# A change to a kernel

A Trainium2 kernel in raw Bass. Each change is traced through the code before it is run; then its result is given, and at the end why.

## The inputs

From the reference program:

~~~python
kernel_name = 'mk_gps_d1_gnn_r8_c06a70'
~~~

The reference program's inputs, by name, type and shape:

~~~text
x: float32 [6250, 512]
src: int32 [100000]
dst: int32 [100000]
L0_gnn_W_src: float32 [512, 512]
L0_gnn_b_src: float32 [512]
L0_gnn_W_dst: float32 [512, 512]
L0_gnn_b_dst: float32 [512]
L0_gnn_W_val: float32 [512, 512]
L0_gnn_b_val: float32 [512]
L0_gnn_attn_l: float32 [8, 64]
L0_gnn_attn_r: float32 [8, 64]
L0_mix_W_qkv: float32 [512, 1536]
L0_mix_random_matrix: float32 [64, 32]
L0_mix_W_out: float32 [512, 512]
L0_mix_b_out: float32 [512]
L0_ffn_Wr: float32 [512, 8]
L0_ffn_W1: float32 [8, 512, 256]
L0_ffn_W2: float32 [8, 256, 512]
~~~

## The kernel

This version passes the check below. Parts that the changes do not touch are left out, as marked.

~~~python
from contextlib import ExitStack
import numpy as np
import concourse.bass as bass
from concourse import mybir
F32 = mybir.dt.float32
F32R = mybir.dt.float32r
I32 = mybir.dt.int32
U16 = mybir.dt.uint16
BF16 = mybir.dt.bfloat16
ALU = mybir.AluOpType
ACT = mybir.ActivationFunctionType
AX = mybir.AxisListType
ENGINE = mybir.EngineType
P = 128
N, D, E = 6250, 512, 100000
H, HF = 8, 64
HD = 32
X, XF = 8, 256
KC = D // P
NT = -(-N // P)
NP = NT * P
U = 16
ET = -(-E // (P * U)) * U
EP = ET * P
ST = ET + NT - 1
NCH = ST // U
KB = -(-ET // P)
TB = -(-ST // P)
HS = ST // 2
BIG = 1.0e30
ROUND = 1.5 * 2.0 ** 23
NEG_SLOPE = 0.2
LN_EPS = 1e-5
V = 4
DH = D + H
SETUP_DMAS, WEIGHT_DMAS, EXPERT_DMAS = 9, 7, 7
RG = 7
NG = NT // RG
TOP = 2
CAP = NP
XT = (TOP * NP - X) // P + X
SPARE = 8
# ... lines 43 to 48 stand in the diff
    "acc_shut", "bk_mm", "blr_set", "c_half", "c_out", "chunk_in0", "chunk_in1", "dlt", "dst_out",
    "dummy_set", "e_gelu", "e_hhi", "e_hmm", "e_ht", "e_htp", "e_lin", "e_out", "e_sub", "e_tp", "e_xhi",
    "e_xt", "e_ymm", "ends_in", "ends_out", "er_mm", "er_split", "ev_tp", "experts_in", "fac_in", "fl_mm",
    "fold_mm", "fold_out", "fold_v", "g_in", "g_mm", "g_out", "g_zero", "hot_t", "jn_den", "jn_m", "jn_x",
    "lg_mm", "lg_tp", "lg_xt", "lk_done", "lk_mm", "local_out", "m_in", "m_tp", "mx_b", "mx_mm", "mx_n1",
    "mx_n2", "mx_norm", "mx_out", "mx_q0", "mx_q1", "mx_q2", "mx_q3", "mx_qn", "mx_st0", "mx_st1", "mx_st2",
    "mx_st3", "p_exp", "p_row", "p_set", "pj_kexp", "pj_kf", "pj_kmin", "pj_ks", "pj_kv", "pj_q", "pj_qf",
    "pj_st0", "pj_st1", "pj_tp", "pj_tt", "pj_v", "pj_vout", "pj_x0", "pj_x1", "pj_x2", "pj_x3", "pj_xhi",
    "pj_xn", "pj_xt", "prep_link", "pw_hi", "pw_lo", "qf_st0", "qf_st1", "r_exp", "r_sum", "r_zeroed",
    "rb_mm", "rescaled", "rows_in0", "rows_in1", "rt_exp", "rt_link", "rt_mask", "rt_pos", "rt_rank",
    "rt_sub", "sc_mm", "sc_out", "sel_in", "sel_mm", "setup_in", "st_agg", "st_eps", "st_inv", "st_seen",
    "start_mm", "step_idx", "step_mm", "step_pv", "tab_begun", "tab_cols", "tab_mm", "tab_rows", "tables_in",
    "tabs_ready", "tabs_ready2", "tok_put", "v_set", "w_hi", "w_lo", "weights_in", "wo_in", "xn_st0",
    "xn_st1", "xn_st2", "xn_st3", "y_slots")
def quarter(j, n=NT, u=4):
    return 16 * ((n - 1 - j) // u + 1)
def chained(first, count, *users):
    done, table = count, {}
    for name, n in users:
        table[name] = (first, done)
        done += n
    return table
REUSED = {
# ... lines 72 to 77 left out
    **chained("rows_in0", 16 * U * NCH // 2, ("cy_in0", 0)),
    **chained("rows_in1", 16 * U * NCH // 2, ("cy_in1", 0)),
# ... lines 80 to 82 left out
    **chained("tables_in", 32, ("tok_cleared", 16), ("ey_st3", 0)),
    **chained("mx_n1", NT, ("act_step", ST)),
    **chained("p_row", 3, ("tok_zero", 1)),
    **chained("st_seen", NT, ("jn_bn", NT)),
    **chained("st_agg", NT, ("jn_ag", NT)),
    **chained("st_eps", NT, ("jn_eps", NT)),
    **chained("st_inv", NT, ("jn_inv", NT)),
    **chained("pj_xn", NT, ("jn_xn", NT)),
}
def turns(eng, body, n=NT, u=2, peeled=1, left=0):
    for t in range(u * peeled):
        body(t, t % u, t // u)
    with eng.Fori(peeled, n // u - left) as i:
        for j in range(u):
# ... lines 97 to 110 stand in the diff
def room_of(eng, d):
    return eng.snap((d & 1) * (2 * D), min_val=0, max_val=2 * D)
def next_tile(eng, d, turn):
    return eng.snap((d + turn).with_bounds(min_val=0, max_val=NT - 1))
def wait_past(eng, sem, t, lag):
    if not isinstance(t, int) or t >= lag:
        eng.wait_ge(sem, t + (1 - lag))
def not_last(t, n=NT):
    return not (isinstance(t, int) and t == n - 1)
def later(t, lag):
    return not isinstance(t, int) or t >= lag
def gps_layer(nc, x, src_rows, dst_rows, dst_last, w_src, b_src, w_dst, b_dst, w_val, b_val, attn_l,
              attn_r, w_qk_t, w_v, r_mat, w_out, b_out, w_r, w_1, w_2, out):
    v_table = nc.dram_tensor("v_table", (NP, DH), F32, kind="Internal").ap()
# ... lines 125 to 133 left out
    def rows(dram, t):
        return dram[bass.ds(t * P, P), :]
    with ExitStack() as ctx:
# ... lines 137 to 141 left out
        col_no = sb("col_no", [P, P])
# ... lines 143 to 158 left out
        chunk_conn = sb("chunk_conn", [H, NCH])
        chunk_dst = sb("chunk_dst", [H, NCH])
# ... lines 161 to 164 left out
        r_all = sb("r_all", [P, H])
# ... lines 166 to 170 left out
        diag = sb("diag", [H, H])
        hot_first = sb("hot_first", [H, P])
        ARENA = 45400
        with nc.sbuf_tensor("arena", [P, ARENA], F32) as arena:
# ... lines 175 to 196 left out
        def at(off, *shape, dt=None):
            n = int(np.prod(shape))
            assert off + n <= ARENA, (off, shape)
            v = arena[:, off:off + n]
            if dt is not None:
                v = v.bitcast(dt)
            if len(shape) == 2:
                v = v.rearrange("p (a b) -> p a b", a=shape[0])
            elif len(shape) == 3:
                v = v.rearrange("p (a b c) -> p a b c", a=shape[0], b=shape[1])
            return v
# ... lines 208 to 226 left out
        first_tab = at(o, NCH // 2 + 1, dt=U16); o += NCH // 2 + 1
        turn_tab = at(o, NCH // 2 + 1, dt=U16); o += NCH // 2 + 1
# ... lines 229 to 258 left out
        s_wqt = at(o, 8, D); o += 8 * D
        s_al = at(o, D); o += D
        s_ar = at(o, D); o += D
        s_bs = at(o, D); o += D
        s_bd = at(o, D); o += D
        assert o <= 26448, o
        o = b_end
        g_mat = at(o, 2, D); o += 2 * D
        ks_diag = at(o, 2, P); o += 2 * P
        qf = at(o, 4, 2, P); o += 8 * P
        xm = at(o, 4, D); o += 4 * D
        norm = [at(o + i * 2 * P, 2 * P) for i in range(2)]; o += 4 * P
        qn = [at(o + i * 2 * P, 2, P) for i in range(2)]; o += 4 * P
# ... lines 272 to 278 stand in the diff
        pen = at(o, 2, P + 1); o += 2 * (P + 1)
        assert o <= 26448, o
        o = b_end
        e_buf = at(o, U, H); o += U * H
        t_fwd = at(o, P); o += P
        t_full = at(o, P); o += P
        m_t = at(o, P); o += P
        acc_kept = at(o, 2, HALF); o += DH
        e_flat = e_buf.rearrange("p s h -> p (s h)")
        e_halves = e_buf.rearrange("p s (i h) -> p s i h", i=2)
        wr = at(wr_at, KC, X)
        w1 = at(w1_at, KC, X * XF)
        w2 = at(w2_at, 2, X * D)
# ... lines 292 to 316 left out
        first = sb("first", [P, 2, RG])
# ... lines 318 to 320 left out
        gates = sb("gates", [P, NT, TOP])
        slot_of = sb("slot_of", [P, NT, TOP], I32)
        e_tiles = sb("e_tiles", [P, X])
        e_cum = sb("e_cum", [P, X])
        e_past = sb("e_past", [P, X])
        e_cols = sb("e_cols", [P, 6])
        x_tab = sb("x_tab", [1, P], U16)
        row_tab = sb("row_tab", [1, P], U16)
        e_idx = sb("e_idx", [P, 8], I32)
        e_start = sb("e_start", [P, X - 1])
        e_shift = sb("e_shift", [P, X - 1])
        er_flat = er_parts.rearrange("p t i h -> p (t i h)")
        er_all_flat = er_all.rearrange("p t h -> p (t h)")
# ... lines 334 to 340 stand in the diff
            if name not in sems:
                sems[name] = sem(name)
            return sems[name]
        for name in SEMAPHORES:
            s(name)
        block = ctx.enter_context(nc.Block())
        def apart(eng, sem_, value):
            if not isinstance(value, int):
                value = eng.to_reg(value)
                eng.wait_ge(s("p_set"), 1)
            eng.wait_ge(sem_, value)
        def past(name, value):
            return s(name), value + REUSED.get(name, (name, 0))[1]
        def by_chunk(w):
            return w.rearrange("(c p) n -> p c n", p=P)
        def bcast(row_ap):
            return row_ap.broadcast_to([P, row_ap.shape[-1]])
# ... lines 358 to 361 left out
        def looked_up(engine, table, t, n, top):
            return nc.values_load_multi_w_load_instructions(
                table[0:1, bass.ds(t, n)], engines=(engine,), min_val=0, max_val=top,
                skip_runtime_bounds_check_because="the tables count edge tiles and node tiles, whatever dst holds")[1]
        def chunk_places(engine, c, n):
            return list(zip(looked_up(engine, first_tab, c, n, NT - 1), looked_up(engine, turn_tab, c, n, 2 ** U - 1)))
        @block.sync
        def _(sp):
            for dst, src in ((dst_f.bitcast(I32), dst_rows.rearrange("(b p) e -> p b e", p=P)),
                             (src_f.bitcast(I32), src_rows.rearrange("(b p) e -> p b e", p=P)),
                             (s_last[0:NT - 1, :].bitcast(I32), dst_last.broadcast_to([NT - 1, ET])),
# ... lines 373 to 375 left out
            def proj(t, j, r):
                wait_past(sp, s("pj_kv"), t, 4)
                sp.dma_start(xs[:, j, :], rows(x, t)).then_inc(s(f"pj_x{j}"), 16)
                if later(t, 3):
                    v_store(t - 3, (j - 3) % 2)
                if later(t, 4):
# ... lines 382 to 403 left out
            def mix(t, j, r):
                if later(t, 4):
# ... lines 406 to 408 left out
                if later(t, 3):
# ... lines 410 to 415 left out
            def tile_store(d, j):
                end, = looked_up(ENGINE.SP, tile_tab, d + 1, 1, past("act_step", ST)[1])
# ... lines 418 to 422 left out
            sp.wait_ge(s("step_mm"), ST)
            sp.wait_ge(s("step_idx"), NCH + 1)
# ... lines 425 to 460 left out
            def experts(t, j, r):
                wait_past(sp, s("e_tp"), t, 8)
                row_, = looked_up(ENGINE.SP, row_tab, t, 1, ROWS - P)
                sp.dma_start(e_idx[:, j:j + 1], token_of[bass.ds(row_, P), :]).then_inc(s(f"ei_in{j}"), 16)
                if later(t, 8):
# ... lines 466 to 484 left out
        def _(pool):
# ... lines 486 to 492 left out
            pool.iota(col_no[:], [[1, P]], base=0, channel_multiplier=0, **kw).then_inc(s("p_set"), 1)
# ... lines 494 to 509 left out
            def deviation(t, slot, r):
                apart(pool, s("st_agg"), t + 1)
                pool.tensor_scalar(ag2[:, slot, 1:2], ag2[:, slot, 1:2], LN_EPS, None, ALU.add).then_inc(s("st_eps"), 1)
                pool.wait_ge(s("st_eps"), t + 1)
                pool.tensor_tensor(ag2[:, slot, 1:2], ag2[:, slot, 1:2], power[:], ALU.pow).then_inc(s("st_inv"), 1)
            turns(pool, deviation)
            pool.wait_ge(s("pj_st0"), 16 * (NT // 2 + 1))
            pool.wait_ge(s("pj_st1"), 16 * (NT // 2))
            pool.wait_ge(s("ends_out"), 1)
            pool.wait_ge(s("g_out"), 2)
            pool.wait_ge(s("local_out"), 2)
            pool.wait_ge(s("tables_in"), 32)
            def look_up(c, j):
                pool.tensor_copy(idx[:, j, :], ends_src[:, bass.ds(c * U, U)]).then_inc(s("step_idx"), 1)
            def values(c, j, r):
                wait_past(pool, s("e_lin"), c, 3)
# ... lines 526 to 533 stand in the diff
            look_up(0, 0)
            turns(pool, values, NCH, 4)
            pool.wait_ge(s("step_pv"), ST)
            pool.wait_ge(*past("act_step", ST))
            pool.wait_ge(*past("fin_st", 16 * NT))
            pool.memset(no_token, 0).then_inc(s("tok_zero"), 1)
            pool.wait_ge(*past("tok_cleared", 16))
            def put_tokens(t):
                pool.wait_ge(s("rt_pos"), t // RG + 1)
                for k in range(TOP):
                    pool.indirect_dma_start(token_of, bass.IndirectOffsetOnAxis(ap=slot_of[:, t, k:k + 1], axis=0),
                                            token_no[:, t:t + 1], None).then_inc(s("tok_put"), 16)
            LAG = RG + 4
            for t in range(NT):
# ... lines 548 to 560 left out
            def fetch(t, j, r):
                apart(pool, *past(f"ei_in{j}", r * 16 + 16))
                if later(t, 4):
                    apart(pool, s("e_tp"), t - 3)
                pool.indirect_dma_start(xg[:, j % 4, :], None, xn_table,
                                        bass.IndirectOffsetOnAxis(ap=e_idx[:, j:j + 1], axis=0)).then_inc(s(f"eg_in{j % 4}"), 16)
# ... lines 567 to 570 left out
            for t in range(NT):
# ... lines 572 to 574 left out
                for k in range(TOP):
                    pool.indirect_dma_start(cy[:, j * TOP + k, :], None, y_table,
                                            bass.IndirectOffsetOnAxis(ap=slot_of[:, t, k:k + 1], axis=0)).then_inc(s(f"cy_in{j}"), 16)
        @block.scalar
        def _(act):
# ... lines 580 to 600 left out
            def keep_q(t, slot, r):
                act.wait_ge(s("pj_kv"), t + 1)
                if later(t, 2):
                    act.wait_ge(s(f"qf_st{slot}"), r * 16)
                act.activation(q_out[:, slot, :], bank[5][:, 0:2 * P], ACT.Copy).then_inc(s("pj_qf"), 1)
            def proj(t, slot, r):
                if later(t, 1):
# ... lines 608 to 628 left out
            def chunk_in(c, b):
                act.dma_start(locals_[:, b, :], local_table[bass.ds(c * U, U), :].rearrange("s e -> (s e)").unsqueeze(0)
                              .broadcast_to([P, U * P])).then_inc(s(f"chunk_in{b}"), 16)
                act.dma_start(pen[:, b, :], pen_table[bass.ds(c * U, U), :].unsqueeze(1).broadcast_to([U, H, P + 1]))\
                    .then_inc(s(f"chunk_in{b}"), 16)
            def factor(c):
                act.wait_ge(s("dlt"), c + 1)
                act.activation(factor_h[:], factor_h[:], ACT.Exp).then_inc(s("r_exp"), 1)
            def weights(c, b):
                act.wait_ge(s("e_sub"), c + 1)
                act.activation(score_cols(b), score_cols(b), ACT.Exp).then_inc(s("p_exp"), 1)
            def snapshot(t, room):
                if later(t, 1):
                    act.wait_ge(*past("act_step", t))
                act.wait_ge(s("step_mm"), t + 2)
                act.activation(halves(fin[:, bass.ds(room, DH)], HALF), halves(ps[:, bass.ds(room, 2 * D)], D)[:, :, 0:HALF],
# ... lines 645 to 668 stand in the diff
            def weights_hi(c):
                hi, w = (w1_hi[c], w1[:, c, :]) if c < KC else (w2_hi[c - KC], w2[:, c - KC, :])
                for i in range(1 + c // KC):
                    cols = slice(i * X * XF, (i + 1) * X * XF)
                    act.activation(hi[:, cols], w[:, cols], ACT.Copy).then_inc(s("w_hi"), 1)
            def group_exp(g):
                act.wait_ge(s("rt_sub"), g + 1)
                act.activation(pr[:], pr[:], ACT.Exp).then_inc(s("rt_exp"), 1)
            def divided(t):
                j = t % 4
                act.wait_ge(s("jn_den"), 2 * t + 2)
                for h in range(H):
                    cols = slice(h // 4 * HALF + h % 4 * HF, h // 4 * HALF + h % 4 * HF + HF)
# ... lines 682 to 703 left out
            def expert(t, slot, r):
# ... lines 705 to 707 left out
                if not (isinstance(t, int) and t == XT - 1):
# ... lines 709 to 716 left out
        def _(dve):
            dve.wait_ge(s("p_set"), 15)
            dve.tensor_scalar(tri[:], col_no[:], p_no[:], None, ALU.is_gt)
            dve.tensor_copy(sel_t[:].rearrange("h (s i) -> h s i", s=U), ident[0:H, 0:H].unsqueeze(1).broadcast_to([H, U, H]))
            dve.tensor_reduce(sel_h[:], ident[:].rearrange("p (s h) -> p h s", s=U), AX.X, ALU.add)
            dve.tensor_reduce(mask_s[:], ident[:].rearrange("p (s h) -> p s h", s=U), AX.X, ALU.add)
            dve.tensor_copy(sel_ends[:, 0, :], ident[:, 0:1].broadcast_to([P, H]))
            dve.tensor_copy(sel_ends[:, 1, :], ident[:, P - 1:P].broadcast_to([P, H]))
            dve.tensor_scalar(taken[:], col_no[:, 0:X], float(CAP), None, ALU.mult).then_inc(s("rt_link"), 1)
# ... lines 726 to 735 left out
            step_of(dve.tensor_reduce(small[0:R_, 0:1], s_last[0:R_, :], AX.X, ALU.add))
# ... lines 737 to 741 left out
            for w, a, b, lo in ((s_w, s_al, s_bs, 0), (s_w2, s_ar, s_bd, H)):
# ... lines 743 to 746 left out
                dve.tensor_reduce(wlr[:, :, lo:lo + H], s_tmp.rearrange("p c (h f) -> p c h f", f=HF), AX.X, ALU.add)\
# ... lines 748 to 753 left out
                dve.tensor_reduce(blr[:, lo:lo + H], s_tmp[:, 0, :].rearrange("p (h f) -> p h f", f=HF), AX.X, ALU.add)\
# ... lines 755 to 819 left out
            power_row, bits = odd[:, 0:U], odd[:, U:U + NCH]
# ... lines 821 to 824 left out
            step_of(dve.tensor_tensor(in_chunks[1], in_chunks[0], power_row.unsqueeze(1).broadcast_to([1, NCH, U]), ALU.mult))
            step_of(dve.tensor_reduce(bits, in_chunks[1], AX.X, ALU.add))
            dve.tensor_copy(turn_tab[0:1, 0:NCH], bits)
            dve.memset(turn_tab[0:1, NCH:NCH + 2], 0)
            dve.tensor_copy(first_tab[0:1, 0:NCH], d_r[:, 0:ST:U])
            dve.memset(first_tab[0:1, NCH:NCH + 2], 0)
# ... lines 831 to 840 left out
            def stats(t, j, r):
# ... lines 842 to 844 left out
                apart(dve, s("st_seen"), t + 1)
# ... lines 846 to 866 left out
            def proj(t, j, r):
                slot = j % 2
                if later(t, 1):
# ... lines 870 to 872 left out
                if not isinstance(t, int) or t < NT - 2:
                    stats(t + 2, (j + 2) % 4, (r if j < 2 else r + 1))
                if later(t, 1):
                    features(t - 1)
                dve.wait_ge(s("sc_mm"), t + 1)
                if later(t, 2):
                    dve.wait_ge(s(f"pj_st{slot}"), ((r * 2 + 1) if j >= 2 else r * 2) * 16)
                parts = bank[7][:, 0:4 * H].rearrange("p (i n) -> p n i", i=2)
                dve.tensor_reduce(halves(vs[:, slot, :], HALF)[:, :, D // 2:], parts[:, 0:H, :].rearrange("p (a h) i -> p a h i", a=2),
                                  AX.X, ALU.add)
                dve.tensor_reduce(er_all_flat[:, bass.ds(t * H, H)], parts[:, H:2 * H, :], AX.X, ALU.add).then_inc(s("sc_out"), 1)
                dve.wait_ge(s("pj_v"), t + 1)
                dve.tensor_tensor(halves(vs[:, slot, :], HALF)[:, :, 0:D // 2], halves(bank[2], D // 2), halves(bv_all, D // 2), ALU.add)\
                    .then_inc(s("pj_vout"), 1)
                if later(t, 1):
# ... lines 888 to 895 left out
            turns(dve, proj, NT, 4, left=1)
# ... lines 897 to 926 left out
            def mix(t, j, r):
# ... lines 928 to 936 left out
                if later(t, 1):
# ... lines 938 to 940 left out
                dve.wait_ge(s("mx_mm"), t + 1)
                dve.tensor_tensor(xm[:, j, :], xm[:, j, :], bank[2 + j % 2], ALU.add).then_inc(s("mx_out"), 1)
            turns(dve, mix, NT, 4)
            mix_out(NT - 1, 0)
            NL = 9
            def link_b(ins, c, k):
                ins.then_inc(s("prep_link"), 1)
                apart(dve, s("prep_link"), c * NL + (k + 1))
            def of_steps(col):
                return col.unsqueeze(2).broadcast_to([P, U, 2])
            def turned_hot(c, b, r):
                dve.wait_ge(s(f"chunk_in{b}"), 32 * (r + 1))
                wait_past(dve, s("er_mm"), c, 1)
# ... lines 954 to 960 stand in the diff
            def run_max(c, b):
                dve.wait_ge(s("ev_tp"), c + 1)
                link_b(dve.tensor_tensor_scan(t_fwd, pen[:, b, 0:P], prep[:, 0:P], -BIG, ALU.add, ALU.max), c, 2)
                link_b(dve.tensor_tensor_scan(t_full[:, ::-1], pen[:, b, 1:P + 1][:, ::-1], t_fwd[:, ::-1], -BIG, ALU.add, ALU.max), c, 3)
                dve.tensor_tensor(b_ends[:], of_steps(mask_s[:]), t_full[:, 0:P:P - 1].unsqueeze(1).broadcast_to([P, U, 2]), ALU.mult)\
                    .then_inc(s("ends_in"), 1)
            def linked(c):
                link_b(dve.tensor_copy(pen_h[:], pens[0:H, bass.ds(c * (2 * U), 2 * U + 1)]), c, 4)
                dve.wait_ge(s("lk_mm"), c + 1)
                link_b(dve.tensor_tensor_scan(g_fwd[:], pen_h[:, 0:2 * U], prep[0:H, P:P + 2 * U], carry[:, 0:1], ALU.add, ALU.max), c, 5)
                dve.tensor_tensor_scan(g_lk[:, ::-1], pen_h[:, 1:2 * U + 1][:, ::-1], g_fwd[:, ::-1], -BIG, ALU.add, ALU.max)\
                    .then_inc(s("lk_done"), 1)
                apart(dve, s("lk_done"), c + 1)
                dve.scalar_tensor_tensor(factor_h[:], carry[:], g_lk[:, 0:1], chunk_conn[:, bass.ds(c, 1)], ALU.subtract, ALU.mult)\
                    .then_inc(s("dlt"), 1)
            def joined_max(c, b):
                dve.wait_ge(s("r_exp"), c + 1)
                dve.tensor_copy(carry[:], g_lk[:, 2 * U - 1:2 * U])
                dve.scalar_tensor_tensor(diag[:], ident[0:H, 0:H], factor_h[:, 0:1], ident[0:H, 0:H], ALU.mult, ALU.subtract)
                dve.tensor_scalar(hot_first[:], col_no[0:H, :], chunk_dst[:, bass.ds(c, 1)], None, ALU.is_equal).then_inc(s("fac_in"), 1)
                dve.wait_ge(s("bk_mm"), c + 1)
                link_b(dve.tensor_tensor(picked[:], prep[:, P + 2 * U:P + 4 * U].rearrange("p (s i) -> p s i", i=2), of_steps(mask_s[:]), ALU.mult), c, 6)
                link_b(dve.tensor_reduce(f_l[:], picked[:].rearrange("p s i -> p i s"), AX.X, ALU.add), c, 7)
                link_b(dve.tensor_tensor_scan(t_fwd, pen[:, b, 0:P], t_full, f_l[:, 0:1], ALU.add, ALU.max), c, 8)
                dve.tensor_tensor_scan(m_t[:, ::-1], pen[:, b, 1:P + 1][:, ::-1], t_fwd[:, ::-1], f_l[:, 1:2], ALU.add, ALU.max)\
                    .then_inc(s("m_in"), 1)
            def shifted(c, b):
                dve.wait_ge(s("m_tp"), c + 1)
                dve.tensor_tensor(score_cols(b), e_halves, prep[:, 2 * P:3 * P].rearrange("p (s i h) -> p s i h", s=U, i=2), ALU.subtract)\
                    .then_inc(s("e_sub"), 1)
            def factored(c):
# ... lines 992 to 998 stand in the diff
                acc = halves(ps[:, bass.ds(base, 2 * D)], D)
                by_head = r_all[:].rearrange("p (i h) -> p i h", i=2)
                weighed(acc_kept, acc[:, :, 0:HALF], by_head)
                dve.tensor_tensor(acc_kept[:, :, D // 2:], acc[:, :, D // 2:HALF], by_head, ALU.mult).then_inc(s("rescaled"), 1)
            def weighed(out_, in_, by_head):
                return dve.tensor_tensor(out_[:, :, 0:D // 2].rearrange("p i (h f) -> p i h f", h=H // 2),
# ... lines 1005 to 1012 stand in the diff
                weighed(v, v, v[:, :, D // 2:]).then_inc(s("step_pv"), 1)
            def chunk(c, b, r, own):
                more = not (isinstance(c, int) and c == NCH - 1)
                n, q = 1 - b, (r if b == 0 else r + 1)
                for i in range(U):
                    if i % V == 0:
                        found(c * U + i, i)
# ... lines 1020 to 1030 stand in the diff
                    elif i == 9:
                        linked(c + 1)
                    elif i == 11:
# ... lines 1034 to 1043 stand in the diff
            scored(0, 0, 0)
            run_max(0, 0)
            linked(0)
# ... lines 1047 to 1053 stand in the diff
                    cols = slice(i * X * XF, (i + 1) * X * XF)
                    dve.wait_ge(s("w_hi"), c + i + 1 if c < KC else KC + 2 * (c - KC) + i + 1)
                    dve.tensor_tensor(lo[:, cols], w[:, cols], hi[:, cols].bitcast(F32), ALU.subtract).then_inc(s("w_lo"), 1)
            def inverted(t):
                j = t % 4
                dve.wait_ge(*past(f"jn_a{j}", 16 * (t // 4 + 1)))
                dve.tensor_scalar_max(r_den[:, j, :].rearrange("p (i h) -> p i h", i=2), halves(da[:, j, :], HALF)[:, :, D // 2:], 1e-16)\
                    .then_inc(s("jn_den"), 1)
                dve.wait_ge(s("jn_den"), 2 * t + 1)
                dve.reciprocal(r_den[:, j, :], r_den[:, j, :]).then_inc(s("jn_den"), 1)
            def join(t):
                j = t % 4
                dve.wait_ge(s("jn_m"), t + 1)
                dve.wait_ge(*past(f"jn_b{j}", 16 * (t // 4 + 1)))
                dve.tensor_tensor(halves(dx[:, j, :], D // 2), halves(da[:, j, :], HALF)[:, :, 0:D // 2], halves(dx[:, j, :], D // 2), ALU.add).then_inc(s("jn_x"), 1)
# ... lines 1069 to 1083 left out
            def over(v, n):
                return v.unsqueeze(2).broadcast_to([P, RG, n])
            def route(g):
                logits = bank[2 + g % 2][:, 0:RG * X].rearrange("p (t e) -> p t e", e=X)
                dve.wait_ge(s("lg_mm"), (g + 1) * RG)
                link(dve.tensor_reduce(lmax[:], logits, AX.X, ALU.max))
                dve.tensor_tensor(pr[:], logits, over(lmax[:], X), ALU.subtract).then_inc(s("rt_sub"), 1)
                dve.wait_ge(s("rt_exp"), g + 1)
                link(dve.tensor_reduce(psum_[:], pr[:], AX.X, ALU.add))
                link(dve.reciprocal(psum_[:], psum_[:]))
                link(dve.tensor_tensor(pr[:], pr[:], over(psum_[:], X), ALU.mult))
                for k in range(TOP):
                    gate = gates[:, g * RG:(g + 1) * RG, k]
                    link(dve.tensor_reduce(gate, pr[:], AX.X, ALU.max))
                    link(dve.tensor_tensor(sel[:, k], pr[:], over(gate, X), ALU.is_equal))
                    link(dve.tensor_tensor(sel[:, k], sel[:, k], rank_w[:].unsqueeze(1).broadcast_to([P, RG, X]), ALU.mult))
                    link(dve.tensor_reduce(first[:, k], sel[:, k], AX.X, ALU.max))
                    link(dve.tensor_tensor(sel[:, k], sel[:, k], over(first[:, k], X), ALU.is_equal))
# ... lines 1102 to 1105 left out
                link(dve.tensor_tensor(place[:], bank[4][:, 0:RG * X].rearrange("p (t e) -> p t e", e=X),
                                       taken[:].unsqueeze(1).broadcast_to([P, RG, X]), ALU.add))
# ... lines 1108 to 1110 left out
                link(dve.tensor_reduce(first[:], sel[:], AX.X, ALU.add))
                dve.tensor_copy(slot_of[:, g * RG:(g + 1) * RG, :].rearrange("p t k -> p k t"), first[:]).then_inc(s("rt_pos"), 1)
# ... lines 1113 to 1127 left out
            link(dve.scalar_tensor_tensor(e_tiles[:], col_no[:, 0:X], -float(CAP), taken[:], ALU.mult, ALU.add))
# ... lines 1129 to 1132 left out
            link(dve.tensor_scalar(e_start[:], col_no[:, 1:X], float(CAP), None, ALU.mult))
            link(dve.tensor_scalar(e_past[:], e_cum[:], p_no[:], None, ALU.is_le))
            link(dve.tensor_reduce(e_cols[:, 0:1], e_past[:], AX.X, ALU.add))
            link(dve.tensor_tensor(e_past[:], e_past[:], e_tiles[:], ALU.mult))
            link(dve.tensor_reduce(e_cols[:, 2:3], e_past[:], AX.X, ALU.add))
# ... lines 1138 to 1148 left out
            def y_out(t, j, r):
                dve.wait_ge(s("e_ymm"), t + 1)
                if later(t, 4):
                    dve.wait_ge(*past(f"ey_st{j}", r * 16))
                dve.tensor_copy(ys[:, j, :], bank[5 + j % 2]).then_inc(s("e_out"), 1)
            def expert(t, j, r):
                slot = j % 2
                if not (isinstance(t, int) and t == XT - 1):
                    x_lo(t + 1, 1 - slot)
                if later(t, 1):
# ... lines 1159 to 1169 left out
            by_slot = slot_flat.unsqueeze(2).broadcast_to([P, NT * TOP, X - 1])
            link(dve.tensor_tensor(later_e, by_slot, e_start[:].unsqueeze(1).broadcast_to([P, NT * TOP, X - 1]), ALU.is_ge))
            link(dve.tensor_tensor(later_e, later_e, e_shift[:].unsqueeze(1).broadcast_to([P, NT * TOP, X - 1]), ALU.mult))
            link(dve.tensor_reduce(slots, later_e, AX.X, ALU.add))
# ... lines 1174 to 1184 left out
        def _(pe):
            def product(dst, pairs, opened=True, closed=True):
                n = len(pairs)
                for i, (a, b) in enumerate(pairs):
                    last = pe.matmul(dst, a, b, start=(opened and i == 0), stop=(closed and i == n - 1))
                return last
# ... lines 1191 to 1194 left out
            def split_product(dst, parts, opened=True, closed=True):
                return product(dst, [pair for a, a_lo, b, b_lo in parts for pair in ((a, b), (a, b_lo), (a_lo, b))],
                               opened, closed)
            pe.wait_ge(s("tab_begun"), 1)
            for i in range(2):
                product(bank[4 + i][:, 0:HS], [(ones[0:NT - 1, :], s_cnt[0:NT - 1, i * HS:(i + 1) * HS])])
            pe.transpose(bank[7][0:1, 0:NT - 1], small[0:NT - 1, 1:2], ident[0:NT - 1, 0:NT - 1]).then_inc(s("start_mm"), 1)
            for b in range(TB):
                w = min(P, ST - b * P)
                last = product(bank[6][0:w, b:b + 1], [(s_cnt[0:NT - 1, b * P:b * P + w], ones[0:NT - 1, 0:1])])
            last.then_inc(s("tab_mm"), 1)
            pe.wait_ge(s("weights_in"), WEIGHT_DMAS * 16)
            for c in range(KC):
                for j in range(8):
                    last = product(bank[c][:, j * HF:(j + 1) * HF], [(s_wqt[:, j, c * P:(c + 1) * P], r_diag)])
# ... lines 1210 to 1212 left out
            for b in range(TB):
# ... lines 1214 to 1217 left out
                product(bank[b // 4][:, at_], [(dst_f[:, kb, :], pick) for kb, pick in picks])
                product(bank[2 + b // 4][:, at_], [(src_f[:, kb, :], pick) for kb, pick in picks])
                last = product(bank[4 + b // 4][0:w, b % 4 * P:b % 4 * P + P], [(pick, dst_f[:, kb, :]) for kb, pick in picks])
            last.then_inc(s("sel_mm"), 1)
            pe.wait_ge(s("dst_out"), 1)
            for e in range(2):
                for i in range(2):
                    last = product(bank[2 * e + i][0:H, 0:HS], [(sel_ends[:, e, :], dst_local[:, i * HS:(i + 1) * HS])])
# ... lines 1226 to 1231 left out
            def projected(dst, slot, hi, lo, t, n):
                if not later(t, 1):
                    pe.wait_ge(s("pw_lo"), n)
                return split_product(dst, [(*x_chunk(slot, c), hi[:, c, :], lo[:, c, :]) for c in range(KC)])
            def scores(t, slot):
                wait_past(pe, s("sc_out"), t, 1)
                if not later(t, 1):
# ... lines 1239 to 1241 left out
                product(dst, [(part, wlr_hl[:, c, :, :].rearrange("p i n -> p (i n)")) for c in range(KC) for part in x_chunk(slot, c)],
                        opened=False).then_inc(s("sc_mm"), 1)
            def kv(t, j):
# ... lines 1245 to 1249 left out
                opened, closed = not later(t, 1), not not_last(t)
                for c in range(2):
                    product(key_sum[c], [(kf[:, c * P:(c + 1) * P], xs[:, j, :])], opened, closed)
                for c in range(2):
                    last = product(bank[5][:, 2 * P + c:2 * P + c + 1], [(kf[:, c * P:(c + 1) * P], real_row[:, bass.ds(t, 1)])])
# ... lines 1255 to 1259 left out
            def proj(t, j, r):
# ... lines 1261 to 1265 left out
                if later(t, 1):
# ... lines 1267 to 1278 left out
            for j in range(KC):
                last = product(bank[2][:, j * HF:(j + 1) * HF],
# ... lines 1281 to 1285 left out
            for c in range(2):
                last = product(bank[c], [(kvt_diag[:, j, :], wo[:, j, :]) for j in (2 * c, 2 * c + 1)])
            last.then_inc(s("g_mm"), 1)
            pe.wait_ge(s("g_out"), 2)
            def mixed(t, slot):
                pe.wait_ge(s("mx_qn"), t + 1)
                wait_past(pe, s("mx_out"), t, 2)
                product(bank[2 + slot], [(qn[slot][:, c, :], g_mat[:, c, :]) for c in range(2)]).then_inc(s("mx_mm"), 1)
            def mix(t, j, r):
                slot = j % 2
                pe.wait_ge(s(f"mx_q{j}"), r * 16 + 16)
                wait_past(pe, s("mx_n1"), t, 2)
                for c in range(2):
                    last = product(bank[slot][:, c * P:(c + 1) * P], [(ks_diag[:, c, :], qf[:, j, c, :])])
                last.then_inc(s("mx_norm"), 1)
                if later(t, 1):
# ... lines 1302 to 1316 stand in the diff
            def gathered_ends(c):
                pe.wait_ge(s("ends_in"), c + 1)
                product(prep[0:H, P:P + 2 * U], [(sel_h[:], b_ends[:].rearrange("p s i -> p (s i)"))]).then_inc(s("lk_mm"), 1)
            def spread_ends(c):
                pe.wait_ge(s("lk_done"), c + 1)
                product(prep[:, P + 2 * U:P + 4 * U], [(sel_t[:], g_lk[:])]).then_inc(s("bk_mm"), 1)
            def turned_max(c):
                pe.wait_ge(s("m_in"), c + 1)
# ... lines 1325 to 1331 stand in the diff
                for h in range(2):
                    last = nothing(ps[:, bass.ds(acc + h * D, HALF)], HALF, opened, closed)
                return last
            def step(t, i, b, d, turn):
                acc = room_of(pe, d)
                pe.wait_ge(s("step_pv"), t + 1)
                for h in range(2):
                    last = pe.matmul(ps[:, bass.ds(acc + h * D, HALF)], hot[:, i // V % 2, i % V, :],
                                     vg[:, b * U + i, h * HALF:(h + 1) * HALF], start=False, stop=False)
                last.then_inc(s("step_mm"), 1)
                other = ((acc + 2 * D) & (4 * D - 1)).with_bounds(min_val=0, max_val=2 * D)
                with pe.If(turn):
                    empty(acc, False, True)
                    pe.wait_ge(s("fin_st"), d * 16 + past("fin_st", -16)[1])
                    freed, = looked_up(ENGINE.PE, tile_tab, d, 1, past("act_step", ST)[1])
                    pe.wait_ge(s("act_step"), freed)
# ... lines 1348 to 1353 stand in the diff
                if later(c, 1):
                    pe.wait_ge(s("rescaled"), c)
                    for h in range(2):
                        pe.matmul(ps[:, bass.ds(base + h * D, HALF)], ident[:], acc_kept[:, h, :], start=True, stop=False)
                for i in range(U):
                    turn = turn_of(pe, bits, i)
                    step(c * U + i, i, b, d, turn)
# ... lines 1361 to 1390 stand in the diff
            empty((NT - 1) % 2 * 2 * D, False, True).then_inc(s("step_mm"), 1)
            def logits(t):
                g, i = t // RG, t % RG
                pe.wait_ge(s("lg_xt"), t + 1)
                if i == 0 and g >= 2:
                    pe.wait_ge(s("rt_sub"), g - 1)
                product(bank[2 + g % 2][:, i * X:(i + 1) * X], [(lg_xt[:, t % 2, c * P:(c + 1) * P], wr[:, c, :]) for c in range(KC)])\
                    .then_inc(s("lg_mm"), 1)
            def ranks(g):
                pe.wait_ge(s("rt_mask"), g + 1)
                if g:
                    pe.wait_ge(s("rt_pos"), g)
                by_tile = bank[4][:, 0:RG * X].rearrange("p (t e) -> p t e", e=X)
                pe.matmul(by_tile, tri[:], chosen[:], start=True, stop=False)
                for i in range(RG - 1):
                    n = RG - 1 - i
                    pe.matmul(by_tile[:, i + 1:, :], ones_b[:], chosen[:, i:i + 1, :].broadcast_to([P, n, X]), start=False, stop=(n == 1))
# ... lines 1408 to 1432 left out
            def e_hidden(t, slot, x):
                pe.wait_ge(s("e_xt"), t + 1)
                wait_past(pe, s("e_gelu"), t, 2)
                cols = bass.ds(x * XF, XF)
# ... lines 1437 to 1439 left out
            def e_summed(t, slot, x):
                pe.wait_ge(s("e_ht"), t + 1)
                wait_past(pe, s("e_out"), t, 2)
                cols = bass.ds(x * D, D)
# ... lines 1444 to 1446 left out
            def expert(t, j, r):
                slot = j % 2
                if later(t, 1):
                    before, x = looked_up(ENGINE.PE, x_tab, t - 1, 2, X - 1)
                else:
                    x, = looked_up(ENGINE.PE, x_tab, t, 1, X - 1)
                e_hidden(t, slot, x)
                if not (isinstance(t, int) and t == XT - 1):
                    e_turned(t + 1, (j + 1) % 4, (r if j < 3 else r + 1))
                if later(t, 1):
# ... lines 1457 to 1462 left out
            x, = looked_up(ENGINE.PE, x_tab, XT - 1, 1, X - 1)
# ... lines 1464 to 1502 left out
~~~

## The check

Each version is built for the chip and then run in the instruction-level simulator with its race detector on. The run must end, and the outputs must be finite and agree with the reference within bounds. A version can fail by a data race, a semaphore race, a deadlock, NaN or inf, wrong values, a read of memory that it has not written, or a refusal by the build. The simulator fills memory that was never written with NaN and refuses most reads of bytes that still belong to an earlier tile. The race detector takes semaphore waits and drains, with what follows from them, as order. Queue order serves between TensorE's matmuls and transposes, except in the row-tile case below; on another engine it does not order a compute instruction's write after an earlier compute instruction's read, whatever the distance. It also counts as data races, when nothing orders them, two engines on one PSUM bank and 32-partition quadrant, reads included; two matmuls from different row tiles of one tiling mode into one bank and quadrant; and two Pool instructions in which different Q7 cores both read or both write the same 16 partitions, the cores being counted from each operand's start partition. A wait on an engine's compute instruction covers its earlier compute instructions. Most reads of SBUF or PSUM bytes last written under another tensor's name are refused, padding included.

## Change 1, to the kernel above

~~~diff
--- before.py
+++ after.py
@@ -43,6 +43,7 @@
 ROWS = X * CAP + SPARE * P
 HALF = D // 2 + H // 2
 PREP, DUMMY = 4, 5
+BETWEEN = (2, 4, 6, 7, 9, 10)
 assert NT % RG == 0 and XT <= P and XT - (TOP * NP) // P <= SPARE and ROWS < 2 ** 16 and XT % 8 == 1
 assert NT % 4 == 1 and ST % U == 0 and NCH % 4 == 0 and U * H == P and U % V == 0 and NT * H <= D
 SEMAPHORES = (
@@ -97,14 +98,14 @@
             body(i * u + j, j, i)
     for t in range((n // u - left) * u, n):
         body(t, t % u, t // u)
-def chunks(eng, body, places, ahead):
+def chunks(eng, body, places, ahead, left=1):
     for c in range(2):
         body(c, c, 0, places(c, ahead + 1))
-    with eng.Fori(1, NCH // 2 - 1) as i:
+    with eng.Fori(1, NCH // 2 - left) as i:
         own = places(i * 2, ahead + 2)
         for j in range(2):
             body(i * 2 + j, j, i, own[j:j + ahead + 1])
-    for c in range(NCH - 2, NCH):
+    for c in range(NCH - 2 * left, NCH):
         body(c, c % 2, c // 2, places(c, ahead + 1))
 def turn_of(eng, bits, i):
     return eng.snap((bits >> i) & 1, min_val=0, max_val=1)
@@ -272,7 +273,7 @@
         assert o <= ARENA
         o = 0
         vg = at(o, 2 * U, DH); o += 2 * U * DH
-        hot = at(o, 2, V, P); o += 2 * V * P
+        hot = at(o, U // V, V, P); o += U * P
         fin = at(o, 6 * DH); o += 6 * DH
         hot_t = at(o, U * P // 2, dt=BF16); o += U * P // 2
         locals_ = at(o, U * P, dt=BF16).rearrange("p (b n) -> p b n", b=2); o += U * P
@@ -334,7 +335,7 @@
         ps = ctx.enter_context(nc.psum_tensor("ps", [P, 8 * D], F32))
         bank = [ps[:, i * D:(i + 1) * D] for i in range(8)]
         key_sum = [bank[3], bank[6]]
-        prep = bank[PREP]
+        prep, spread = bank[PREP], bank[7][:, 0:U * 3 * H]
         sems = {}
         def s(name):
             name = REUSED.get(name, (name, 0))[0]
@@ -526,8 +527,8 @@
                 look_up(c + 1, (j + 1) % 4)
                 apart(pool, s("step_idx"), c + 1)
                 for i in range(U):
-                    if later(c, 2):
-                        apart(pool, s("step_mm"), c * U + (i + 1 - 2 * U))
+                    if later(c, 2) and i % 2 == 0:
+                        apart(pool, s("step_mm"), c * U + (i + 2 - 2 * U))
                     pool.indirect_dma_start(vg[:, j % 2 * U + i, :], None, v_table,
                                             bass.IndirectOffsetOnAxis(ap=idx[:, j, i:i + 1], axis=0))\
                         .then_inc(s(f"rows_in{j % 2}"), 16)
@@ -645,24 +646,25 @@
                                ACT.Copy).then_inc(s("act_step"), 1)
             def chunk(c, b, r, own):
                 more = not (isinstance(c, int) and c == NCH - 1)
-                if not (isinstance(c, int) and c >= NCH - 2):
-                    chunk_in(c + 2, b)
                 rooms = looked_up(ENGINE.Activation, room_tab, c * U, U, DUMMY * D)
                 for i in range(U):
                     snapshot(c * U + i, rooms[i])
                     if not more:
                         continue
-                    if i == 10:
+                    if i == 4:
                         factor(c + 1)
-                    elif i == 12:
+                    elif i == 7:
                         weights(c + 1, 1 - b)
+                        if not (isinstance(c, int) and c >= NCH - 3):
+                            chunk_in(c + 3, 1 - b)
             act.wait_ge(s("tables_in"), 32)
             act.wait_ge(s("mx_out"), NT)
             chunk_in(0, 0)
             chunk_in(1, 1)
             factor(0)
             weights(0, 0)
-            chunks(act, chunk, lambda c, n: (None,) * n, 0)
+            chunk_in(2, 0)
+            chunks(act, chunk, lambda c, n: (None,) * n, 0, 2)
             act.wait_ge(s("step_mm"), ST)
             act.wait_ge(*past("fin_st", 16 * NT))
             act.wait_ge(s("experts_in"), EXPERT_DMAS * 16)
@@ -954,7 +956,7 @@
                 dve.tensor_scalar(hot_t, locals_[:, b, :], p_no[:], None, ALU.is_equal).then_inc(s("hot_t"), 1)
             def scored(c, b, r):
                 dve.wait_ge(s("er_mm"), c + 1)
-                link_b(dve.tensor_reduce(e_buf, prep[:, 0:U * 3 * H].rearrange("p (s i h) -> p s h i", s=U, i=3), AX.X, ALU.add), c, 0)
+                link_b(dve.tensor_reduce(e_buf, spread.rearrange("p (s i h) -> p s h i", s=U, i=3), AX.X, ALU.add), c, 0)
                 dve.wait_ge(s(f"rows_in{b}"), 16 * U * (r + 1))
                 link_b(dve.tensor_tensor(e_halves, e_halves, score_cols(b), ALU.add), c, 1)
                 dve.scalar_tensor_tensor(e_flat, e_flat, NEG_SLOPE, e_flat, ALU.mult, ALU.max).then_inc(s("e_lin"), 1)
@@ -992,7 +994,7 @@
                 dve.wait_ge(s("rb_mm"), c)
                 if later(c, 2):
                     apart(dve, s("rescaled"), c - 1)
-                dve.tensor_scalar(r_all[:], bank[7][:, 0:H], 1.0, None, ALU.add).then_inc(s("r_sum"), 1)
+                dve.tensor_scalar(r_all[:], prep[:, 3 * P:3 * P + H], 1.0, None, ALU.add).then_inc(s("r_sum"), 1)
             def rescaled(c, base):
                 apart(dve, s("r_sum"), c)
                 apart(dve, s("acc_shut"), c)
@@ -1005,8 +1007,8 @@
                                          in_[:, :, 0:D // 2].rearrange("p i (h f) -> p i h f", h=H // 2),
                                          by_head.unsqueeze(3).broadcast_to([P, 2, H // 2, HF]), ALU.mult)
             def found(t, i):
-                wait_past(dve, s("step_mm"), t, V + 1)
-                dve.tensor_tensor(hot[:, i // V % 2], col_no[:].unsqueeze(1).broadcast_to([P, V, P]),
+                wait_past(dve, s("step_mm"), t, U - V + 1)
+                dve.tensor_tensor(hot[:, i // V], col_no[:].unsqueeze(1).broadcast_to([P, V, P]),
                                   dst_local[:, bass.ds(t, V)].unsqueeze(2).broadcast_to([P, V, P]), ALU.is_equal)
             def step(i, b):
                 v = halves(vg[:, b * U + i, :], HALF)
@@ -1020,11 +1022,14 @@
                     if i == 0:
                         dve.wait_ge(s("p_exp"), c + 1)
                     step(i, b)
-                    if i == 1 and later(c, 1):
-                        rescaled(c, room_of(dve, own[0][0]))
+                    if i == 3 and later(c, 1):
+                        factored(c)
+                        rescaled(c, room_of(dve, own[0]))
                     if not more:
                         continue
-                    if i == 5:
+                    if i == 4 and not (isinstance(c, int) and c == NCH - 2):
+                        turned_hot(c + 2, b, r + 1)
+                    elif i == 5:
                         scored(c + 1, n, q)
                     elif i == 7:
                         run_max(c + 1, n)
@@ -1034,10 +1039,6 @@
                         joined_max(c + 1, n)
                     elif i == 13:
                         shifted(c + 1, n)
-                    elif i == 14:
-                        factored(c + 1)
-                    elif i == 15 and not (isinstance(c, int) and c == NCH - 2):
-                        turned_hot(c + 2, b, r + 1)
             dve.wait_ge(s("mx_out"), NT)
             dve.memset(halves(ps[:, DUMMY * D:(DUMMY + 2) * D], D)[:, :, 0:HALF], 0.0).then_inc(s("dummy_set"), 1)
             turned_hot(0, 0, 0)
@@ -1047,7 +1048,7 @@
             joined_max(0, 0)
             shifted(0, 0)
             turned_hot(1, 1, 0)
-            chunks(dve, chunk, lambda c, n: chunk_places(ENGINE.DVE, c, n), 0)
+            chunks(dve, chunk, lambda c, n: looked_up(ENGINE.DVE, first_tab, c, n, NT - 1), 0)
             def weights_lo(c):
                 lo, hi, w = (w1_lo[c], w1_hi[c], w1[:, c, :]) if c < KC else (w2_lo[c - KC], w2_hi[c - KC], w2[:, c - KC, :])
                 for i in range(1 + c // KC):
@@ -1302,15 +1303,18 @@
                     mixed(t - 1, 1 - slot)
             turns(pe, mix, NT, 4)
             mixed(NT - 1, 0)
-            def expanded(c, d, bits):
-                pe.wait_ge(s("hot_t"), c + 1)
-                wait_past(pe, s("e_sub"), c, 1)
-                for i in range(U):
-                    last = product(prep[:, i * 3 * H:(i + 1) * 3 * H],
+            def expanded(c, first, n, d, bits):
+                if first == 0:
+                    pe.wait_ge(s("hot_t"), c + 1)
+                    wait_past(pe, s("e_lin"), c, 1)
+                for i in range(first, first + n):
+                    last = product(spread[:, i * 3 * H:(i + 1) * 3 * H],
                                    [(hot_t[:, i * P:(i + 1) * P], er_flat[:, bass.ds(d * (3 * H), 3 * H)])])
                     if i < U - 1:
                         d = next_tile(pe, d, turn_of(pe, bits, i))
-                last.then_inc(s("er_mm"), 1)
+                if first + n == U:
+                    last.then_inc(s("er_mm"), 1)
+                return d
             def turned_e(c):
                 pe.wait_ge(s("e_lin"), c + 1)
                 pe.transpose(prep[:, 0:P], e_flat, ident[:]).then_inc(s("ev_tp"), 1)
@@ -1325,7 +1329,8 @@
                 pe.transpose(prep[:, 2 * P:3 * P], m_t, ident[:]).then_inc(s("m_tp"), 1)
             def factors(c):
                 pe.wait_ge(s("fac_in"), c + 1)
-                product(bank[7][:, 0:H], [(hot_first[:], diag[:])]).then_inc(s("rb_mm"), 1)
+                pe.wait_ge(s("e_sub"), c + 1)
+                product(prep[:, 3 * P:3 * P + H], [(hot_first[:], diag[:])]).then_inc(s("rb_mm"), 1)
             def nothing(dst, n, opened, closed):
                 return pe.matmul(dst, zeros[0:1, 0:P], zeros[0:1, 0:n], start=opened, stop=closed)
             def empty(acc, opened, closed):
@@ -1348,6 +1353,7 @@
                     empty(other, True, False)
             def chunk(c, b, r, own):
                 d, bits = own[0]
+                d2 = own[2][0] if len(own) > 2 else None
                 base = room_of(pe, d)
                 more = not (isinstance(c, int) and c == NCH - 1)
                 ahead = not (isinstance(c, int) and c >= NCH - 2)
@@ -1361,30 +1367,32 @@
                     d = next_tile(pe, d, turn)
                     if not more:
                         continue
-                    if i == 5:
+                    if i == 1:
                         turned_e(c + 1)
-                    elif i == 7:
+                    elif i == 3:
                         gathered_ends(c + 1)
-                    elif i == 9:
+                    elif i == 5:
                         spread_ends(c + 1)
-                    elif i == 11:
+                    elif i == 8:
+                        turned_max(c + 1)
+                    elif i == 13:
                         factors(c + 1)
-                    elif i == 12:
-                        turned_max(c + 1)
+                    elif i in BETWEEN and ahead:
+                        d2 = expanded(c + 2, BETWEEN.index(i) * 2, 2, d2, own[2][1])
                 if more:
                     empty(room_of(pe, d), False, True).then_inc(s("acc_shut"), 1)
                 if ahead:
-                    expanded(c + 2, *own[2])
+                    expanded(c + 2, 2 * len(BETWEEN), U - 2 * len(BETWEEN), d2, own[2][1])
             pe.wait_ge(s("mx_out"), NT)
             pe.wait_ge(s("dummy_set"), 1)
             pe.wait_ge(s("er_split"), 5)
             begun = chunk_places(ENGINE.PE, 0, 2)
-            expanded(0, *begun[0])
+            expanded(0, 0, U, *begun[0])
             turned_e(0)
             gathered_ends(0)
             spread_ends(0)
             turned_max(0)
-            expanded(1, *begun[1])
+            expanded(1, 0, U, *begun[1])
             empty(0, True, False)
             chunks(pe, chunk, lambda c, n: chunk_places(ENGINE.PE, c, n), 2)
             pe.wait_ge(*past("fin_st", 16 * (NT - 2)))
~~~

### Trace

1. The diff, hunk by hunk.
- `BETWEEN` is a new tuple of PE step positions.
- `chunks` gains `left`.
- `hot` grows from 2 to `U // V` = 4 groups.
- `spread` is new, in bank 7; `prep` stays bank 4.
- Pool `values` waits on `step_mm` every second gather.
- ACT `chunk` moves `factor` to i=4 and `weights` to i=7, and prefetches c+3.
- DVE `scored` reads `spread`.
- DVE `factored` reads `prep[:, 384:392]`.
- DVE `found` writes `hot[:, i // V]` with lag 13.
- DVE `chunk` moves `factored` and `rescaled` to i=3 and `turned_hot` to i=4; its places come from `first_tab` only.
- PE `expanded` is cut into parts that write `spread`.
- PE `factors` writes `prep` and waits on `e_sub`.
- PE `chunk` has a new order of helpers.

2. Constants: NT = 49, ET = 784, ST = 832, NCH = 52. `chunks` with left=1 loops i=1..24 and peels 50 and 51. With left=2 it loops i=1..23 and peels 48..51. All 52 chunks run once either way.

3. Space. `vg` 16640 + `hot` 2048 + `fin` 3120 + `hot_t` 1024 + `locals_` 2048 = 24880 words. `hot` grew by 1024 words. One line between `locals_` and `pen` is not printed, so the total cannot be formed in full; with `pen` at 258 the visible part is 25138 against 26448.

4. Pool. For even i the wait is `step_mm >= 16c + i + 2 - 32`. The gather at i+1 overwrites the row read by step 16c+i+1-32, which that count covers. Closed.

5. ACT. `chunk_in(c + 3, 1 - b)` overwrites the `locals_` and `pen` slot of chunk c+1. It follows `weights(c + 1)`, which waits `e_sub >= c+2`. That increment comes from `shifted(c+1)` at DVE i=13, after `joined_max(c+1)` at i=11, the last reader of that `pen` slot, and after `turned_hot(c+1)`. The last prefetch is c=48 for chunk 51. Chunks 0, 1 and 2 are preloaded. Closed.

6. Bank 7. Does PE overwrite `spread` before `scored` reads it? `expanded(c+2, 0, ...)` at PE i=2 waits `e_lin >= c+2`, and `e_lin` of chunk c+1 follows the reduce over `spread` at DVE i=5. `hot_t` for c+2 is written at DVE i=4 after `er_mm >= c+2`. The parts are 6×2 = 12 blocks plus 4 at the end, 16 in all, and only the last increments `er_mm`. Closed.

7. Bank 4. `factors(c+1)` at PE i=13 waits for `e_sub >= c+2`, past every DVE read of `prep` for chunk c+1. DVE reads the result at i=3 of the next chunk after `rb_mm`. PE's next write to bank 4 is `turned_e` at i=1 of that chunk, behind `pe.wait_ge(s("rescaled"), c)`, and `rescaled` follows `r_sum`. Closed.

8. Is there a cycle of waits? PE i=1 needs `e_lin` (DVE i=5). PE i=3 needs `ends_in` (DVE i=7), which needs `ev_tp` from PE i=1. PE i=5 needs `lk_done` (DVE i=9), which needs `lk_mm` from PE i=3. ACT `factor` at i=4 needs `dlt` (DVE i=9) after `step_mm` for step 5, issued before `spread_ends`. PE i=8 needs `m_in` (DVE i=11), which needs `r_exp` and `bk_mm`. ACT i=7 and PE i=13 need `e_sub` (DVE i=13), which needs `m_tp` from PE i=8. DVE i=3 needs `rb_mm` and `acc_shut` from the previous chunk. `found` at i=12 needs `step_mm >= 16c`. No cycle among these.

9. `hot`, DVE side. `found(t, i)` writes group `i // V`: 0, 1, 2, 3 at i = 0, 4, 8, 12. At t=16 the wait is `step_mm >= 16 - 12 = 4`, meaning steps 0..3 are finished. This fits readers where group 0 is read only by steps 0..3.

10. `hot`, PE side. The printed `step` reads `hot[:, i // V % 2, i % V, :]`, and that line lies between two hunks, so it is unchanged. Step 8 therefore reads group 0, step 12 reads group 1, and groups 2 and 3 are written but never read. In chunk 0, step 8 multiplies by the selection built for step 0's destinations. The values are finite but belong to another tile of edges.

11. Does anything still order the DVE write at t=16 (group 0) after PE steps 8..11, which read group 0? The explicit wait gives only steps 0..3. Other waits DVE has passed during chunk 0:
- i=3: `factored` is skipped for c=0.
- i=4 and i=5: `er_mm` of earlier expansions.
- i=7: `ev_tp`, PE i=1.
- i=9: `lk_mm`, PE i=3.
- i=11: `r_exp`, after ACT snapshot 4, which saw six steps; and `bk_mm`, PE i=5.
- i=13: `m_tp`, issued by `turned_max` after PE step 8.
So PE steps 0..8 are covered by i=13, and steps 9, 10 and 11 are not.

12. Could `p_exp` close it? `dve.wait_ge(s("p_exp"), c + 1)` stands after `found` at i=0, hence too late. It also carries only ACT snapshot 7, which waits for `step_mm >= 9`, that is steps 0..8. The row gathers for chunk 1 have no step wait at all, and for later c they reach only steps below 16(c-1) before `scored(c)`. None covers steps 9..11.

13. The semaphore `step_pv` runs from DVE to PE: it puts PE step 9 after DVE's weighing and says nothing about the matmul's completion. Thus PE's reads of `hot[:, 0, 1..3]` in steps 9..11 and DVE's write of all of `hot[:, 0]` in `found(16, 0)` are unordered across two engines. The Trainium skill (big-picture page) describes the engines as independent processors synchronized only by semaphores, and calls unsynchronized access to the same memory a hazard. The same pair recurs at every chunk boundary.

14. Group 1, for completeness: `found(20, 4)` follows `rescaled` at DVE i=3, which waited `acc_shut`, issued after PE step 15. Those reads by steps 12..15 are ordered. Only group 0 races.

15. Ranking. The lag of `U - V + 1` assumes four groups on both sides, while PE still cycles through two. That gives an unordered read and write of `hot[:, 0]` at the first chunk boundary, found from the order graph whatever the timing. It also gives wrong aggregates, which would appear only when outputs are compared at the end. The race is met first, so the forecast is a data race, with wrong values behind it.

Verdict before the run: it fails with a data race (chance of passing: 3 in 100).

### Result

The version failed with a data race.

~~~text
RaceCondition: Single-core race (core 0)
WRITE(arena) without proper synchronization with prior op READ(arena) which is PE instruction #2486, but this WRITE is only synchronized with PE instructions through #2484.
Prior Instruction I-10863 :  PE Matmult out=[dt.float32@ps_set:R[PE_tmp_10861][[4096, 128], [1, 260]]] in=[dt.float32@arena_set+4940:[[45400, 128], [1, 260]], dt.float32@arena_set+16768:[[45400, 128], [1, 128]]] start_tensor_calc=False stop_tensor_calc=False tile_size=(128, 128) tile_position=(0, 0)  update:S[step_mm]++1
Current Instruction I-7028 : DVE TensorTensor wait:S[step_mm]>=4 out=[dt.float32@arena_set+16640:[[45400, 128], [1, 512]]] in=[dt.float32@col_no_set:[[128, 128], [0, 4], [1, 128]], dt.float32@arena_set+29486:[[45400, 128], [1, 4], [0, 128]]] op=AluOpType.is_equal 
~~~

## Trying a fix

Steps 10 to 13 found it: offset 16768 is 16640 + 128, `hot` group 0, slot 1, and 4940 is the second half of row 9, so #2486 is step 9. The write is `found(16, 0)`. The stale `% 2` in PE's `step` must go.

~~~diff
--- before.py
+++ after.py
@@ -1342,5 +1342,5 @@
                 pe.wait_ge(s("step_pv"), t + 1)
                 for h in range(2):
-                    last = pe.matmul(ps[:, bass.ds(acc + h * D, HALF)], hot[:, i // V % 2, i % V, :],
+                    last = pe.matmul(ps[:, bass.ds(acc + h * D, HALF)], hot[:, i // V, i % V, :],
                                      vg[:, b * U + i, h * HALF:(h + 1) * HALF], start=False, stop=False)
                 last.then_inc(s("step_mm"), 1)
~~~

With four groups on both sides, only steps 0 to 3 read group 0, and `step_mm >= 4` covers them before `found(16, 0)`; the other groups follow the same arithmetic. Each step also reads its own selection. No space or count changes. The remaining risk is a later fault hidden by this early race, in the rotated banks, the prefetch or a left-out line; the printed orders recount clean, so passing is likely. Chance of passing: 86 in 100.

The patched version passed the check.

The run confirms the cure: the patched version passes the check (it was not run on a chip). The one hunk was tested alone, and it brings the reader into line with the four groups that the change set up. It adds no wait and gives up no overlap and no part of the change. The later fault that the forecast feared, hidden behind the race, did not show.

## Why change 1 failed

The rule comes from the message and from the Trainium skill's big-picture page: engines are ordered only through semaphores. Before the change both sides used `% 2`, and lag `V + 1` = 5 waited for the group's last reader. A chip would be harmed too: whatever the timing, the code makes steps 8..15 use groups 0 and 1 instead of 2 and 3 (not run).

The trace in hindsight. The verdict before the first run was right. Steps 9 to 13 decided it: the wait for 4, the unchanged `% 2`, and coverage that ends after step 8.

Step 3 is false in "One line between `locals_` and `pen` is not printed" and "the total cannot be formed in full". The diff prints the block through `locals_`, and `pen` follows directly, so the total is 24880 + 258 = 25138 words against 26448.

The failing run settles the doubt in steps 11 and 12 whether another wait covers step 9. The wrong values of step 10 were not run in isolation; the patched version does not have them.

To carry over. When a change gives a buffer shared by two engines more slots and lengthens the writer's wait lag to match, check that the reader's slot index has the new period too, and find the last reader of each slot before its next write.
